# A change to a kernel

A Trainium2 kernel in raw Bass. Each change is traced through the code before it is run; then its result is given, and at the end why.

## The inputs

From the reference program:

~~~python
kernel_name = 'mk_sandwich_d1_jaxref_r4_07a4d1'
_drawn_inputs = setup_inputs
def setup_inputs(seed: int=0):
    np.random.seed(seed)
    _w = jnp.asarray
    def _L0_attn_setup():
        import jax, jax.numpy as jnp
        import numpy as np
        from jax import lax
        BLOCK_LEN = 128
        NEG_INF = -1000000000.0
        key = jax.random.key(seed)
        ks = jax.random.split(key, 8)
        N, L, Dm = (2, 2048, 1024)
        W, H, dh = (256, 16, 64)
        s = lambda fan: 1.0 / np.sqrt(fan)
        return {'inputs': jax.random.normal(ks[0], (N, L, Dm), jnp.float32), 'conv_w': jax.random.normal(ks[1], (3, Dm, 3 * W), jnp.float32) * s(3 * Dm), 'conv_b': jnp.zeros((3 * W,), jnp.float32), 'wq': jax.random.normal(ks[2], (W, H, dh), jnp.float32) * s(W), 'bq': jnp.zeros((H, dh), jnp.float32), 'wk': jax.random.normal(ks[3], (W, H, dh), jnp.float32) * s(W), 'bk': jnp.zeros((H, dh), jnp.float32), 'wv': jax.random.normal(ks[4], (W, H, dh), jnp.float32) * s(W), 'bv': jnp.zeros((H, dh), jnp.float32), 'wo': jax.random.normal(ks[5], (H, dh, W), jnp.float32) * s(H * dh), 'bo': jnp.zeros((W,), jnp.float32), 'proj_w': jax.random.normal(ks[6], (W, Dm), jnp.float32) * s(W), 'proj_b': jnp.zeros((Dm,), jnp.float32)}
    _L0_attn_in = _L0_attn_setup()
    def _L0_ffn_setup():
        import jax, jax.numpy as jnp
        import numpy as np
        LORA_R = 16
        SCALE = 16.0 / np.sqrt(16.0)
        NUM_EXPERTS = 4
        TOP_K = 2
        IN_F = 1024
        OUT_F = 1024
        key = jax.random.key(seed)
        k_x, k_a, k_b, k_r = jax.random.split(key, 4)
        x = jax.random.normal(k_x, (2, 512, IN_F), dtype=jnp.float32)
        A = jax.random.normal(k_a, (NUM_EXPERTS, LORA_R, IN_F), dtype=jnp.float32) * (1.0 / np.sqrt(IN_F))
        B = jax.random.normal(k_b, (NUM_EXPERTS, OUT_F, LORA_R), dtype=jnp.float32) * 0.02
        Wr = jax.random.normal(k_r, (NUM_EXPERTS, IN_F), dtype=jnp.float32) * 0.02
        return {'x': x, 'A': A, 'B': B, 'Wr': Wr}
    _L0_ffn_in = _L0_ffn_setup()
    _d = {'L0_attn_inputs': _L0_attn_in['inputs'], 'L0_attn_conv_w': _L0_attn_in['conv_w'], 'L0_attn_conv_b': _L0_attn_in['conv_b'], 'L0_attn_wq': _L0_attn_in['wq'], 'L0_attn_bq': _L0_attn_in['bq'], 'L0_attn_wk': _L0_attn_in['wk'], 'L0_attn_bk': _L0_attn_in['bk'], 'L0_attn_wv': _L0_attn_in['wv'], 'L0_attn_bv': _L0_attn_in['bv'], 'L0_attn_wo': _L0_attn_in['wo'], 'L0_attn_bo': _L0_attn_in['bo'], 'L0_attn_proj_w': _L0_attn_in['proj_w'], 'L0_attn_proj_b': _L0_attn_in['proj_b'], 'L0_ffn_A': _L0_ffn_in['A'], 'L0_ffn_B': _L0_ffn_in['B'], 'L0_ffn_Wr': _L0_ffn_in['Wr']}
    _x0 = _d['L0_attn_inputs']
    _d['L0_attn_inputs'] = jax.random.normal(jax.random.fold_in(jax.random.key(seed), 1), (4, 512, 1024), dtype=_x0.dtype)
    del _x0
    return _d
def setup_inputs(seed=0):
    import zlib
    import numpy as np
    out = dict(_drawn_inputs(seed))
    spreads = {'L0_attn_conv_b': (0.0, 0.1),
     'L0_attn_bq': (0.0, 0.1),
     'L0_attn_bk': (0.0, 0.1),
     'L0_attn_bv': (0.0, 0.1),
     'L0_attn_bo': (0.0, 0.1),
     'L0_attn_proj_b': (0.0, 0.1)}
    factors = {}
    for name, (base, spread) in spreads.items():
        noise = np.random.default_rng([zlib.crc32(name.encode()), seed]).standard_normal(out[name].shape)
        drawn = base * np.exp(spread * noise) if base else spread * noise
        out[name] = jnp.asarray(drawn.astype(out[name].dtype))
    for name, factor in factors.items():
        out[name] = (out[name] * factor).astype(out[name].dtype)
    return out
~~~

## The kernel

This version passes the check below. Parts that the changes do not touch are left out, as marked.

~~~python
import concourse.bass as bass
from concourse import mybir
from contextlib import ExitStack
F32 = mybir.dt.float32
I32 = mybir.dt.int32
F32R = mybir.dt.float32r
ALU = mybir.AluOpType
ACT = mybir.ActivationFunctionType
AX = mybir.AxisListType
P = 128
NB, L, D = 4, 512, 1024
TB = L // P
KD = D // P
W = 256
KW = W // P
NC = 3 * KW
C_ORDER = [4, 5, 0, 1, 2, 3]
TAPS = 3
FILT = 4
J_ORDER = [0, 3, 1, 2]
L2 = L // 2
H, DH = 16, 64
HP = H // 2
E, R = 4, 16
ER = E * R
# ... lines 26 to 30 left out
QK_SCALE = 1.0 / DH ** 0.5
NEG_INF = -1e9 / QK_SCALE
CHUNK = 512
# ... lines 34 to 41 stand in the diff
        self.sem, self.where, self.items, self.count = sem, where, [], 0
    def wait(self, *name):
        assert name in self.where, name
        self.items.append(("wait", name))
    def do(self, ins, *names):
        if names:
            self.count += 1
            for n in names:
                assert n not in self.where, n
                self.where[n] = (self.sem, self.count)
        self.items.append(("do", ins, self.sem if names else None, 1))
    def dma(self, out, in_, sem, counts, *names):
        counts[sem.name] = counts.get(sem.name, 0) + 16
        for n in names:
            self.where[n] = (sem, counts[sem.name])
        self.items.append(("do", lambda e: e.dma_start(out, in_), sem, 16))
    def emit(self, eng):
        seen = {}
        for item in self.items:
            if item[0] == "wait":
                sem, value = self.where[item[1]]
                if seen.get(sem.name, 0) < value:
                    eng.wait_ge(sem, value)
                    seen[sem.name] = value
# ... lines 66 to 69 left out
def build(nc, x, conv_w, wq, wk, wv, wo, proj_w, biases, proj_b, aw, b_t, out):
    with ExitStack() as ctx:
        def sb(name, shape, dt=F32):
            return ctx.enter_context(nc.sbuf_tensor(name, shape, dt))
        def sem(name):
            return ctx.enter_context(nc.semaphore(name))
        ident = sb("ident", [P, P])
        mask = sb("mask", [P, P])
        bias = sb("bias", [P, NC + 3 * HP + KW])
        conv_bias = lambda c: bias[:, c:c + 1]
        head_bias = lambda j, h: bias[:, NC + j * HP + h:NC + j * HP + h + 1]
        out_bias = lambda m: bias[:, NC + 3 * HP + m:NC + 3 * HP + m + 1]
# ... lines 82 to 88 stand in the diff
        filt = sb("filt", [P, FILT, L2])
        f_hi = sb("f_hi", [P, KD, FILT, L2], F32R)
        f_lo = sb("f_lo", [P, KD, FILT, L2], F32R)
        c_hi = sb("c_hi", [P, NC, L], F32R)
        c_lo = sb("c_lo", [P, NC, L], F32R)
        q_t = sb("q_t", [P, L])
        k_t = sb("k_t", [P, L])
        v = sb("v", [P, TB, H * DH])
        prob = sb("prob", [P, 2, TB, P])
        prob_t = sb("prob_t", [P, 2, TB * P])
        top = sb("top", [P, 2, TB])
        ntop = sb("ntop", [P, 2, TB])
        total = sb("total", [P, 2, TB])
        rtotal = sb("rtotal", [P, 2, TB])
# ... lines 103 to 106 left out
        work = [sb(f"work{t}", [P, D]) for t in range(TB)]
        y = [v[:, t, :] for t in range(TB)]
        x3_t = prob_t[:, :, :].rearrange("p g (k n) -> p (g k) n", n=P)
        m12 = q_t[:, :].rearrange("p (j n) -> p j n", j=2)
# ... lines 111 to 116 stand in the diff
        stats = sb("stats", [P, TB, 2, nc.vector.BN_STATS_DIM])
        varh = sb("varh", [P, TB])
        newton = sb("newton", [P, TB])
        PR = 2
        logits = sb("logits", [P, PR, E])
        above = sb("above", [P, PR, E, E])
        tied = sb("tied", [P, PR, E, E])
        before = sb("before", [P, PR, E, E])
# ... lines 125 to 129 left out
        mid = sb("mid", [P, PR, ER])
        mid2 = sb("mid2", [P, PR, 2 * ER], F32R)
# ... lines 132 to 141 left out
        where, counts = {}, {}
        pe = Queue(sem("pe_steps"), where)
        act = Queue(sem("act_steps"), where)
        dve = Queue(sem("dve_steps"), where)
# ... lines 146 to 152 stand in the diff
        s_small = sem("s_small")
        s_lora = sem("s_lora")
        links = [0]
# ... lines 156 to 161 left out
        def mm3(dst, w_h, w_l, m_h, m_l, start, stop, *names):
            mm(dst, w_h, m_h, start, False)
            mm(dst, w_h, m_l, False, False)
            mm(dst, w_l, m_h, False, stop, *names)
        uses = dict.fromkeys(banks_of, 0)
        def take(kind):
            n = uses[kind]
            uses[kind] = n + 1
            if n >= 2:
                pe.wait(kind + " read", n - 2)
            return n, banks_of[kind][n % 2]
        def drained(kind):
            for n in range(max(uses[kind] - 2, 0), uses[kind]):
                pe.wait(kind + " read", n)
        summed = nc.dram_tensor("summed_filters", (NC, 2, HALVES, P, CHUNK), F32, kind="Internal").ap()
        def tap_half(tap, c, half):
            rows = slice(half * HALF * P, (half + 1) * HALF * P)
            return conv_w[tap, rows, c * P:(c + 1) * P].rearrange("(k p) n -> p k n", p=P)
        chunks = []
        def conv_chunk(b, c, j, half):
            if j == 0:
                parts = [(0, tap_half(0, c, half))]
            elif j == 3:
                parts = [(0, tap_half(2, c, half))]
            else:
                parts = [(0, summed[c, j - 1, half].rearrange("p (k n) -> p k n", k=HALF))] if b else []
# ... lines 188 to 192 left out
        def plan_chunks(order):
            for name in order:
# ... lines 195 to 200 left out
                    chunks.append((name, CHUNK, [(0, row_tile(proj_w, name[4], name[3] * 512, 512))]))
                elif kind == "qk":
                    chunks.append((name, CHUNK, [(j * KW * P, columns_of(w, name[2] * P, P)) for j, w in enumerate((wq, wk))]))
# ... lines 204 to 273 stand in the diff
            pe.wait("split hi", k)
            pe.wait("split lo", k)
            return k, w_hi[k % SPLIT_SLOTS], w_lo[k % SPLIT_SLOTS]
# ... lines 277 to 305 left out
        def inverse_std(norm, b, t0, n):
            mv, rr, nmr = norms[norm]
            ts = slice(t0, t0 + n)
            for t in range(t0, t0 + n):
                dve.wait("stats", norm, b, t, 1)
            for t in range(t0, t0 + n):
                (link if t == t0 + n - 1 else dve.do)(lambda e, t=t: e.bn_aggr(mv[:, t, :], stats[:, t, :, :]))
            r, h, u = rr[:, ts], varh[:, ts], newton[:, ts]
            link(lambda e: e.tensor_scalar(h, mv[:, ts, 1], EPS, 0.5, ALU.add, ALU.mult))
            link(lambda e: e.tensor_scalar(r.bitcast(I32), h.bitcast(I32), -0.5, GUESS, ALU.mult, ALU.add))
            for _ in range(NEWTON_STEPS):
                link(lambda e: e.tensor_tensor(u, r, r, ALU.mult))
                link(lambda e: e.tensor_tensor(u, u, h, ALU.mult))
                link(lambda e: e.scalar_tensor_tensor(out=r, in0=u, scalar=1.5, in1=r, op0=ALU.subtract, op1=ALU.mult))
            dve.do(lambda e: e.scalar_tensor_tensor(out=nmr[:, ts], in0=mv[:, ts, 0], scalar=-1.0, in1=r,
                                                    op0=ALU.mult, op1=ALU.mult), (norm, b, t0, "std"))
        def scale_row(norm, b, t0, t, dst, src, *names):
            _, rr, nmr = norms[norm]
            act.wait(norm, b, t0, "std")
            act.do(lambda e: e.activation(dst, src, ACT.Identity, bias=nmr[:, t:t + 1], scale=rr[:, t:t + 1]), *names)
        def row_stats(norm, b, t, halves):
            for i, half in enumerate(halves):
                dve.do(lambda e, i=i, half=half: e.bn_stats(stats[:, t, i, :], half), ("stats", norm, b, t, i))
        def load_x(b, t):
# ... lines 330 to 335 stand in the diff
                row_stats("ln1", b, t, [work[t][:, 0:512], work[t][:, 512:1024]])
            inverse_std("ln1", b, 0, TB)
            for t in range(TB):
                scale_row("ln1", b, 0, t, work[t][:, :], work[t][:, :], ("ln1", b, t))
        def turn_x(b, kt):
            i = kt % 2
            buf = v[:, 0, :].rearrange("p (j n) -> p j n", j=FILT) if b == 0 and i else filt[:, :, :]
            pe.wait("ident")
            n, dst = take("turn")
            for t in range(TB):
                pe.wait("ln1", b, t)
                names = [("x turned", b, kt)] if t == TB - 1 else []
                pe.do(lambda e, t=t: e.transpose(dst[:, t * P:(t + 1) * P], work[t][:, kt * P:(kt + 1) * P], ident[:, :]), *names)
            act.wait("x turned", b, kt)
            if b or kt >= 2:
                for j in range(FILT):
                    act.wait("filt", *back(KD, b, kt, 2), j)
            act.do(lambda e: e.activation(xt[i][:, 1:L + 1], dst[:, :], ACT.Copy), ("xt", b, kt), ("turn read", n))
# ... lines 354 to 360 stand in the diff
                    eng.wait("f lo", *back(KD, b, kt, 1))
# ... lines 362 to 367 stand in the diff
                act.wait("filt", b, kt, j)
            act.do(lambda e: e.activation(f_hi[:, kt, :, :], buf, ACT.Copy), ("f hi", b, kt))
            dve.wait("f hi", b, kt)
            dve.do(lambda e: e.tensor_tensor(f_lo[:, kt, :, :], buf, f_hi[:, kt, :, :].bitcast(F32), ALU.subtract),
                   ("f lo", b, kt))
        def back(size, b, i, by):
            return divmod(b * size + i - by, size)
        def conv(b, turn, slot):
            c, j, half = C_ORDER[turn], J_ORDER[slot // HALVES], slot % HALVES
            outer_bank, inner_bank = conv_banks[turn % 2]
            if slot == 0:
                if turn >= 2:
                    pe.wait("conv read", b, turn - 2)
                elif turn == 1:
                    drained("stream")
                elif b:
                    for g in range(2):
                        pe.wait("scores read", b - 1, HP - 1, g)
            acc = outer_bank[:, (j // 3) * L2:(j // 3 + 1) * L2] if j in (0, 3) else inner_bank[:, (j - 1) * L2:j * L2]
            k, wh, wl = use_chunk("conv", b, c, j, half)
            for i in range(HALF):
                kt = half * HALF + i
                pe.wait("f lo", b, kt)
                last = half == HALVES - 1 and i == HALF - 1
                names = [("chunk used", k)] if i == HALF - 1 else []
                names += [("conv", b, c)] if last and slot == SLOTS - 1 else []
                cols = slice(i * P, (i + 1) * P)
                mm3(acc, wh[:, cols], wl[:, cols], f_hi[:, kt, j, :], f_lo[:, kt, j, :], half == 0 and i == 0, last, *names)
# ... lines 396 to 432 stand in the diff
            dve.wait("hi of", *done)
            names = [done] + ([("stream read", n)] if n is not None else [])
            dve.do(lambda e: e.scalar_tensor_tensor(out=lo, in0=acc, scalar=bias_col, in1=hi.bitcast(F32),
                                                    op0=ALU.add, op1=ALU.subtract), *names)
        def project_v(b, n, t):
            if n == 0 and t == 0:
                pe.wait("conv read", b, NC - 2)
            u, acc = take("v")
            toks = slice(t * P, (t + 1) * P)
            for kt in range(KW):
                k, wh, wl = use_chunk("v", b, n, kt)
# ... lines 444 to 448 left out
            act.wait("v full", b, n, t)
            if b:
# ... lines 451 to 479 stand in the diff
            for g in range(2):
                rows = slice(g * DH, (g + 1) * DH)
                pe.wait("qk sb", b, h, 0)
                pe.wait("qk sb", b, h, 1)
                if h:
                    pe.wait("scores read", b, h - 1, g)
# ... lines 486 to 489 left out
            for g in range(2):
                dve.wait("scores", b, h, g)
                if h:
                    dve.wait("prob turned", b, h - 1, g)
                for t in range(TB):
                    dve.do(lambda e, g=g, t=t: e.tensor_tensor_reduce(
                        prob[:, g, t, :], score_banks[g][:, t * P:(t + 1) * P], mask[:, :], 1.0, NEG_INF * 4,
                        ALU.add, ALU.max, top[:, g, t:t + 1]), *([("scores read", b, h, g)] if t == TB - 1 else []))
# ... lines 498 to 518 stand in the diff
                pe.wait("prob", b, h, g)
                for t in range(TB):
                    pe.do(lambda e, g=g, t=t, dst=dst: e.transpose(dst[:, t * P:(t + 1) * P], prob[:, g, t, :], ident[:, :]),
                          *([("prob turned", b, h, g)] if t == TB - 1 else []))
                dve.wait("prob turned", b, h, g)
                if h:
                    dve.wait("pv part", b, h - 1, g)
                dve.do(lambda e, g=g, dst=dst: e.tensor_copy(prob_t[:, g, :], dst[:, :]), ("prob t", b, h, g), ("turn read", n))
        def attend(b, h):
            n, acc = take("stream")
            for g in range(2):
                pe.wait("prob t", b, h, g)
# ... lines 531 to 540 left out
        def project_wo(b, h):
            if h == 0:
                drained("side")
            k, wh, wl = use_chunk("wo", b, h)
            pe.wait("o", b, h)
            for m in range(KW):
                cols = slice(m * P, (m + 1) * P)
# ... lines 548 to 553 left out
        def load_residual(b, t):
            if b + 1 < NB:
                sp.wait("x turned", b + 1, KD - 1)
            sp.dma(work[t][:, :], x[b * TB + t], s_work[t], counts, ("residual", b, t))
        def project_out(b, t0, n):
            for t in (t0, t0 + 1):
                u, acc = take("side")
                toks = slice(t * P, (t + 1) * P)
                for kt in range(KW):
                    k, wh, wl = use_chunk("proj", b, t0, n, kt)
                    pe.wait("po", b, kt)
# ... lines 565 to 591 stand in the diff
                n, dst = take("turn")
                for i in range(4):
# ... lines 594 to 596 left out
                act.wait("x3 turned", b, t, half)
                if t:
                    act.wait("mid", b, t - 1)
# ... lines 600 to 605 stand in the diff
            for kt in range(KD):
# ... lines 607 to 615 stand in the diff
            other = logits[:, :, :].rearrange("p t (o j) -> p t o j", o=1).broadcast_to(wide)
            spread = lambda a, n: a[:, :].rearrange("p (t o) -> p t o", o=1).broadcast_to([P, PR, n])
            dve.wait("logits", b, t0 + 1)
# ... lines 619 to 640 left out
        def turn_mid(b, t0):
            n, dst = take("turn")
            pe.wait("mid2", b, t0)
# ... lines 644 to 646 left out
            act.wait("mid turned", b, t0)
            act.do(lambda e: e.activation(mid_t[:, :, :], dst[:, 0:PR * P].rearrange("p (t n) -> p t n", n=P), ACT.Copy),
                   ("mid_t", b, t0), ("turn read", n))
        def lora_out(b, t):
            pe.wait("mid_t", b, t - t % PR)
            pe.wait("lora lo")
            accs = []
            for j in range(2):
                u, acc = take("side")
                accs.append((u, acc))
# ... lines 657 to 684 stand in the diff
        def chunk_order():
            names = []
# ... lines 687 to 705 left out
            names.extend(("proj", NB - 1, t0, n, kt) for t0 in (0, 2) for n in range(2) for kt in range(KW))
            return names
# ... lines 708 to 718 stand in the diff
        plan_chunks(order)
        number.update((name, k) for k, name in enumerate(order))
# ... lines 721 to 734 stand in the diff
        dve.wait("before", E - 1)
        pe.wait("small")
        for t in range(TB):
            sp.wait("x turned", 0, KD - 1)
            load_x(1, t)
        done = 0
        for b in range(NB):
            conv_chunks(b, done, ALL)
# ... lines 743 to 766 stand in the diff
            finish_wo(b)
            for t in range(TB):
                load_residual(b, t)
        b = NB - 1
        for t0 in (0, 2):
# ... lines 772 to 786 stand in the diff
            block.tensor(pe.emit)
            block.scalar(act.emit)
# ... lines 789 to 817 left out
~~~

## The check

Each version is built for the chip and then run in the instruction-level simulator with its race detector on. The run must end, and the outputs must be finite and agree with the reference within bounds. A version can fail by a data race, a semaphore race, a deadlock, NaN or inf, wrong values, a read of memory that it has not written, or a refusal by the build. The simulator fills memory that was never written with NaN and refuses most reads of bytes that still belong to an earlier tile.

## Change 1, to the kernel above

~~~diff
--- before.py
+++ after.py
@@ -34,8 +34,10 @@
 HALF = CHUNK // P
 HALVES = KD // HALF
 SLOTS = FILT * HALVES
-RAW_SLOTS, SPLIT_SLOTS = 4, 5
-LEAD = 3
+RAW_SLOTS, SPLIT_SLOTS = 5, 6
+SUM_LEAD = 1
+LOW_TURN = {True: 2, False: 3}
+LEAD = 4
 LAG = 3
 class Queue:
     def __init__(self, sem, where):
@@ -82,7 +84,7 @@
         projb = sb("projb", [P, D])
         aw_sb = sb("aw_sb", [P, KD, ER + E])
         lora_b = [sb(f"lora_b{i}", [P, D], F32R) for i in range(2)]
-        raw = [sb(f"raw{i}", [P, CHUNK]) for i in range(RAW_SLOTS)]
+        raw_slots = [sb(f"raw{i}", [P, CHUNK]) for i in range(RAW_SLOTS)]
         w_hi = [sb(f"w_hi{i}", [P, CHUNK], F32R) for i in range(SPLIT_SLOTS)]
         w_lo = [sb(f"w_lo{i}", [P, CHUNK], F32R) for i in range(SPLIT_SLOTS)]
         xt = [sb(f"xt{i}", [P, L + 2]) for i in range(2)]
@@ -111,6 +113,8 @@
         m12_sums = k_t[:, :].rearrange("p (j n) -> p j n", j=2)
         conv_out = prob[:, 0, :, :].rearrange("p t n -> p (t n)")
         tap1, outer, inner = v[:, 1, :], v[:, 2, :], v[:, 3, :]
+        sums = [v[:, 0, :], filt[:, :, :].rearrange("p j n -> p (j n)")]
+        sums = [s[:, a:a + CHUNK] for s in sums for a in (0, CHUNK)]
         norms = {}
         for name in ("ln1", "ln2", "ln3", "ln4"):
             norms[name] = (sb(name + "_mv", [P, TB, 2]), sb(name + "_r", [P, TB]), sb(name + "_nmr", [P, TB]))
@@ -146,7 +150,7 @@
         pool = Queue(sem("pool_steps"), where)
         sp = Queue(sem("sp_steps"), where)
         s_raw = [sem(f"s_raw{i}") for i in range(RAW_SLOTS)]
-        s_store = [sem(f"s_store{i}") for i in range(RAW_SLOTS)]
+        s_store = [sem(f"s_store{i}") for i in range(len(sums))]
         s_work = [sem(f"s_work{t}") for t in range(TB)]
         s_out = [sem(f"s_out{t}") for t in range(TB)]
         s_tap1 = sem("s_tap1")
@@ -204,70 +208,104 @@
                 elif kind == "wo":
                     chunks.append((name, KW * P, [(0, row_tile(wo, name[2], 0, KW * P))]))
         number = {}
-        loaded, split = [0], [0]
-        def free_raw(queue, k):
-            j = k - RAW_SLOTS
-            if j >= 0:
-                queue.wait("split hi", j)
-                queue.wait("split lo", j)
-                name = chunks[j][0]
-                if name[0] == "conv" and name[1] == 0:
-                    _, _, c, f, half = name
-                    queue.wait(*(("outer", c, half) if f in (0, 3) else ("summed stored", c, f, half)))
-        def load_chunks(upto):
-            while loaded[0] <= min(upto, len(chunks) - 1):
+        loaded, split, summed_upto = [0], [0], [0]
+        raw, in_raw, summing = {}, [], []
+        clock, pending = [0], []
+        def later(ticks, step):
+            pending.append((clock[0] + ticks, step))
+        def tick():
+            clock[0] += 1
+            due = [p for p in pending if p[0] <= clock[0]]
+            pending[:] = [p for p in pending if p[0] > clock[0]]
+            for _, step in due:
+                step()
+        def settle():
+            while pending:
+                tick()
+        def load_chunks():
+            while loaded[0] < len(chunks):
                 k = loaded[0]
+                name, _, parts = chunks[k]
+                if parts:
+                    n = len(in_raw)
+                    last = in_raw[n - RAW_SLOTS] if n >= RAW_SLOTS else None
+                    if last is not None and ("split lo", last) not in where:
+                        break
+                    if name[:2] == ("conv", 0) and name[3:] == (0, 0) and not tap1_free(name[2]):
+                        break
+                    if last is not None:
+                        sp.wait("split hi", last)
+                        sp.wait("split lo", last)
+                        if chunks[last][0][:2] == ("conv", 0):
+                            sp.wait("kept", last)
+                    in_raw.append(k)
+                    slot = raw[k] = raw_slots[n % RAW_SLOTS]
+                    for at, src in parts:
+                        kt, cols = src.shape[1], src.shape[2]
+                        sp.dma(slot[:, at:at + kt * cols].rearrange("p (k n) -> p k n", k=kt), src,
+                               s_raw[n % RAW_SLOTS], counts, ("raw", k))
                 loaded[0] += 1
-                name, _, parts = chunks[k]
-                slot = raw[k % RAW_SLOTS]
-                if parts:
-                    free_raw(sp, k)
-                    for at, src in parts:
-                        kt, n = src.shape[1], src.shape[2]
-                        sp.dma(slot[:, at:at + kt * n].rearrange("p (k n) -> p k n", k=kt), src,
-                               s_raw[k % RAW_SLOTS], counts, ("raw", k))
-                if name[0] == "conv" and name[1] == 0:
-                    sum_filters(k, *name[2:])
+                if name[:2] == ("conv", 0) and name[3:] == (0, 0):
+                    load_tap1(name[2])
+        def tap1_free(c):
+            return c == C_ORDER[0] or ("inner", C_ORDER[C_ORDER.index(c) - 1]) in where
+        def load_tap1(c):
+            if c != C_ORDER[0]:
+                sp.wait("inner", C_ORDER[C_ORDER.index(c) - 1])
+            for h in range(HALVES):
+                sp.dma(tap1[:, h * CHUNK:(h + 1) * CHUNK].rearrange("p (k n) -> p k n", k=HALF), tap_half(1, c, h),
+                       s_tap1, counts, ("tap1", c))
         def sum_filters(k, c, j, half):
-            slot = raw[k % RAW_SLOTS]
             cols = slice(half * CHUNK, (half + 1) * CHUNK)
-            if j == 0 and half == 0:
-                for h in range(HALVES):
-                    if c != C_ORDER[0]:
-                        sp.wait("inner", C_ORDER[C_ORDER.index(c) - 1])
-                    sp.dma(tap1[:, h * CHUNK:(h + 1) * CHUNK].rearrange("p (k n) -> p k n", k=HALF), tap_half(1, c, h),
-                           s_tap1, counts, ("tap1", c))
-            if j == 3:
-                k0 = number["conv", 0, c, 0, half]
-                dve.wait("raw", k0)
+            if j == 0:
                 dve.wait("raw", k)
-                dve.do(lambda e: e.tensor_tensor(outer[:, cols], raw[k0 % RAW_SLOTS][:, :], slot[:, :], ALU.add),
-                       ("outer", c, half))
+                if summing:
+                    dve.wait("raw", summing[-1])
+                dve.do(lambda e: e.tensor_copy(outer[:, cols], raw[k][:, :]), ("kept", k))
+            elif j == 3:
+                dve.wait("raw", k)
+                dve.wait("kept", number["conv", 0, c, 0, half])
+                dve.do(lambda e: e.tensor_tensor(outer[:, cols], outer[:, cols], raw[k][:, :], ALU.add), ("outer", c, half), ("kept", k))
                 if half == HALVES - 1:
                     dve.wait("tap1", c)
                     dve.do(lambda e: e.tensor_scalar(inner, tap1, 0.5, None, ALU.mult), ("inner", c))
-            if j in (1, 2):
-                free_raw(dve, k)
+            else:
+                s = len(summing)
+                summing.append(k)
+                dst = sums[s % len(sums)]
+                raw[k] = dst
+                if s >= len(sums):
+                    for reader in ("kept", "split hi", "split lo"):
+                        dve.wait(reader, summing[s - len(sums)])
+                else:
+                    for kt in (KD - 2, KD - 1):
+                        dve.wait("f lo", 0, kt)
                 dve.wait("outer", c, half)
                 dve.wait("inner", c)
-                dve.do(lambda e: e.scalar_tensor_tensor(out=slot[:, :], in0=outer[:, cols], scalar=0.5, in1=inner[:, cols],
+                dve.do(lambda e: e.scalar_tensor_tensor(out=dst, in0=outer[:, cols], scalar=0.5, in1=inner[:, cols],
                                                         op0=ALU.mult, op1=ALU.add if j == 1 else ALU.subtract), ("raw", k))
                 sp.wait("raw", k)
-                sp.dma(summed[c, j - 1, half], slot[:, :], s_store[k % RAW_SLOTS], counts, ("summed stored", c, j, half))
+                sp.dma(summed[c, j - 1, half], dst, s_store[s % len(sums)], counts, ("kept", k))
         def split_chunks(upto):
+            load_chunks()
+            while summed_upto[0] <= min(upto + SUM_LEAD, len(chunks) - 1):
+                k = summed_upto[0]
+                summed_upto[0] += 1
+                if chunks[k][0][:2] == ("conv", 0):
+                    sum_filters(k, *chunks[k][0][2:])
             while split[0] <= min(upto, len(chunks) - 1):
                 k = split[0]
                 split[0] += 1
-                load_chunks(k + RAW_SLOTS - 1)
                 name, n, _ = chunks[k]
-                src, hi, lo = raw[k % RAW_SLOTS][:, 0:n], w_hi[k % SPLIT_SLOTS][:, 0:n], w_lo[k % SPLIT_SLOTS][:, 0:n]
-                low = dve if name[0] == "conv" and name[1] and k % 4 == 0 else pool
-                act.wait("raw", k)
+                src, hi, lo = raw[k][:, 0:n], w_hi[k % SPLIT_SLOTS][:, 0:n], w_lo[k % SPLIT_SLOTS][:, 0:n]
                 if k >= SPLIT_SLOTS:
                     act.wait("chunk used", k - SPLIT_SLOTS)
+                low = dve if k % LOW_TURN[name[0] == "conv"] == 0 else pool
+                act.wait("raw", k)
                 act.do(lambda e, hi=hi, src=src: e.activation(hi, src, ACT.Copy), ("split hi", k))
                 low.wait("split hi", k)
                 low.do(lambda e, lo=lo, hi=hi, src=src: e.tensor_tensor(lo, src, hi.bitcast(F32), ALU.subtract), ("split lo", k))
+                load_chunks()
         def use_chunk(*name):
             k = number[name]
             split_chunks(k + LEAD)
@@ -330,6 +368,9 @@
             if b >= 2:
                 sp.wait("stored", b - 2, t)
             sp.dma(work[t][:, :], x[b * TB + t], s_work[t], counts, ("x", b, t))
+        def next_x(b, t):
+            if b + 2 < NB:
+                load_x(b + 2, t)
         def ln1(b):
             for t in range(TB):
                 dve.wait("x", b, t)
@@ -354,7 +395,7 @@
             d = [xt[i][:, a:a + L - 1:2] for a in range(4)]
             terms = [(0, 2, ALU.subtract), (1, 2, ALU.add), (2, 1, ALU.subtract), (1, 3, ALU.subtract)]
             for j, (p, q, op) in enumerate(terms):
-                eng = dve if b == 0 and j >= 2 else pool
+                eng = dve if j >= 2 else pool
                 eng.wait("xt", b, kt)
                 eng.wait("pad", i, L + 1)
                 if b and (b > 1 or kt):
@@ -362,6 +403,8 @@
                 elif b or kt >= 2:
                     eng.wait("f lo", *back(KD, b, kt, 2))
                 eng.do(lambda e, j=j, p=p, q=q, op=op: e.tensor_tensor(buf[:, j, :], d[p], d[q], op), ("filt", b, kt, j))
+        def split_x(b, kt):
+            buf = v[:, 0, :].rearrange("p (j n) -> p j n", j=FILT) if b == 0 and kt % 2 else filt[:, :, :]
             if b:
                 act.wait("conv", b - 1, C_ORDER[-1])
             for j in range(FILT):
@@ -396,37 +439,43 @@
             if slot == SLOTS - 1:
                 combine(b, turn, c, outer_bank, inner_bank)
         def combine(b, turn, c, outer_bank, inner_bank):
-            act.wait("conv", b, c)
-            if turn:
-                act.wait("m12 sums", b, C_ORDER[turn - 1], 1)
-            elif b:
-                act.wait("scores", b - 1, HP - 1, 1)
-            act.do(lambda e: e.activation(m12, inner_bank[:, :].rearrange("p (j n) -> p j n", j=2), ACT.Copy), ("m12", b, c))
-            if turn:
-                pool.wait("conv read", b, turn - 1)
-            pool.wait("m12", b, c)
-            for i, op in enumerate((ALU.add, ALU.subtract)):
-                pool.do(lambda e, i=i, op=op: e.tensor_tensor(m12_sums[:, i, :], m12[:, 0, :], m12[:, 1, :], op),
-                        ("m12 sums", b, c, i))
-            if turn:
-                dve.wait("c", b, C_ORDER[turn - 1])
-            elif b:
-                dve.wait("prob turned", b - 1, HP - 1, 1)
-            else:
-                dve.wait("lora lo")
-            dve.wait("small")
-            dve.wait("m12 sums", b, c, 0)
-            dve.do(lambda e: e.scalar_tensor_tensor(out=conv_out[:, 0:L:2], in0=outer_bank[:, 0:L2], scalar=conv_bias(c),
-                                                    in1=m12_sums[:, 0, :], op0=ALU.add, op1=ALU.add), ("even", b, c))
-            dve.wait("m12 sums", b, c, 1)
-            dve.do(lambda e: e.scalar_tensor_tensor(out=conv_out[:, 1:L:2], in0=m12_sums[:, 1, :], scalar=conv_bias(c),
-                                                    in1=outer_bank[:, L2:L], op0=ALU.add, op1=ALU.subtract), ("conv read", b, turn))
-            if b:
-                act.wait(*(("qk", b - 1, HP - 1) if c < 2 * KW else ("v full", b - 1, 1, TB - 1)))
-            act.wait("conv read", b, turn)
-            act.do(lambda e: e.activation(c_hi[:, c, :], conv_out, ACT.Copy), ("c hi", b, c))
-            dve.wait("c hi", b, c)
-            dve.do(lambda e: e.tensor_tensor(c_lo[:, c, :], conv_out, c_hi[:, c, :].bitcast(F32), ALU.subtract), ("c", b, c))
+            def out_of_psum():
+                act.wait("conv", b, c)
+                if turn:
+                    act.wait("m12 sums", b, C_ORDER[turn - 1], 1)
+                elif b:
+                    act.wait("scores", b - 1, HP - 1, 1)
+                act.do(lambda e: e.activation(m12, inner_bank[:, :].rearrange("p (j n) -> p j n", j=2), ACT.Copy), ("m12", b, c))
+                if turn:
+                    pool.wait("conv read", b, turn - 1)
+                pool.wait("m12", b, c)
+                for i, op in enumerate((ALU.add, ALU.subtract)):
+                    pool.do(lambda e, i=i, op=op: e.tensor_tensor(m12_sums[:, i, :], m12[:, 0, :], m12[:, 1, :], op),
+                            ("m12 sums", b, c, i))
+            def add_up():
+                if turn:
+                    dve.wait("c", b, C_ORDER[turn - 1])
+                elif b:
+                    dve.wait("prob turned", b - 1, HP - 1, 1)
+                else:
+                    dve.wait("lora lo")
+                dve.wait("small")
+                dve.wait("m12 sums", b, c, 0)
+                dve.do(lambda e: e.scalar_tensor_tensor(out=conv_out[:, 0:L:2], in0=outer_bank[:, 0:L2], scalar=conv_bias(c),
+                                                        in1=m12_sums[:, 0, :], op0=ALU.add, op1=ALU.add), ("even", b, c))
+                dve.wait("m12 sums", b, c, 1)
+                dve.do(lambda e: e.scalar_tensor_tensor(out=conv_out[:, 1:L:2], in0=m12_sums[:, 1, :], scalar=conv_bias(c),
+                                                        in1=outer_bank[:, L2:L], op0=ALU.add, op1=ALU.subtract), ("conv read", b, turn))
+            def split_up():
+                if b:
+                    act.wait(*(("qk", b - 1, HP - 1) if c < 2 * KW else ("v full", b - 1, 1, TB - 1)))
+                act.wait("conv read", b, turn)
+                act.do(lambda e: e.activation(c_hi[:, c, :], conv_out, ACT.Copy), ("c hi", b, c))
+                dve.wait("c hi", b, c)
+                dve.do(lambda e: e.tensor_tensor(c_lo[:, c, :], conv_out, c_hi[:, c, :].bitcast(F32), ALU.subtract), ("c", b, c))
+            later(1, out_of_psum)
+            later(2, add_up)
+            later(3, split_up)
         def split_out(n, acc, hi, lo, bias_col, ready, done):
             act.wait(*ready)
             act.do(lambda e: e.activation(hi, acc, ACT.Identity, bias=bias_col), ("hi of",) + done)
@@ -451,29 +500,28 @@
                 act.wait("moe out", b - 1, t)
             act.do(lambda e: e.activation(v[:, t, n * 512:(n + 1) * 512], acc[:, :], ACT.Copy),
                    ("v", b, n, t), ("v read", u))
-        def project_qk(b, h):
+        def project_qk(b, h, j):
             if h == 0:
                 pe.wait("conv read", b, NC - 1)
             k, wh, wl = use_chunk("qk", b, h)
-            for j, dst in enumerate((q_t, k_t)):
-                n, acc = take("stream")
-                for kt in range(KW):
-                    c = j * KW + kt
-                    pe.wait("c", b, c)
-                    cols = slice((j * KW + kt) * P, (j * KW + kt + 1) * P)
-                    names = [("qk part", b, h, j)] if kt == KW - 1 else []
-                    names += [("qk", b, h), ("chunk used", k)] if kt == KW - 1 and j == 1 else []
-                    mm3(acc[:, :], wh[:, cols], wl[:, cols], c_hi[:, c, :], c_lo[:, c, :], kt == 0, kt == KW - 1, *names)
-                eng = dve if j else act
-                eng.wait("qk part", b, h, j)
-                if h:
-                    eng.wait("scores", b, h - 1, 1)
-                if j:
-                    dve.do(lambda e, acc=acc: e.tensor_scalar(k_t[:, :], acc[:, :], head_bias(1, h), None, ALU.add),
-                           ("qk sb", b, h, 1), ("stream read", n))
-                else:
-                    act.do(lambda e, acc=acc: e.activation(q_t[:, :], acc[:, :], ACT.Identity, bias=head_bias(0, h)),
-                           ("qk sb", b, h, 0), ("stream read", n))
+            n, acc = take("stream")
+            for kt in range(KW):
+                c = j * KW + kt
+                pe.wait("c", b, c)
+                cols = slice((j * KW + kt) * P, (j * KW + kt + 1) * P)
+                names = [("qk part", b, h, j)] if kt == KW - 1 else []
+                names += [("qk", b, h), ("chunk used", k)] if kt == KW - 1 and j == 1 else []
+                mm3(acc[:, :], wh[:, cols], wl[:, cols], c_hi[:, c, :], c_lo[:, c, :], kt == 0, kt == KW - 1, *names)
+            eng = dve if j else act
+            eng.wait("qk part", b, h, j)
+            if h:
+                eng.wait("scores", b, h - 1, 1)
+            if j:
+                dve.do(lambda e: e.tensor_scalar(k_t[:, :], acc[:, :], head_bias(1, h), None, ALU.add),
+                       ("qk sb", b, h, 1), ("stream read", n))
+            else:
+                act.do(lambda e: e.activation(q_t[:, :], acc[:, :], ACT.Identity, bias=head_bias(0, h)),
+                       ("qk sb", b, h, 0), ("stream read", n))
         def scores(b, h):
             if h == 0:
                 drained("v")
@@ -498,21 +546,20 @@
                 dve.wait("scores read", b, h, g)
                 dve.do(lambda e, g=g: e.tensor_scalar(ntop[:, g, :], top[:, g, :], -QK_SCALE, None, ALU.mult),
                        ("ntop", b, h, g))
-                act.wait("ntop", b, h, g)
-                for t in range(TB):
-                    act.do(lambda e, g=g, t=t: e.activation(prob[:, g, t, :], prob[:, g, t, :], ACT.Exp,
-                                                            bias=ntop[:, g, t:t + 1], scale=QK_SCALE,
-                                                            accum_out=total[:, g, t:t + 1]),
-                           *([("exp", b, h, g)] if t == TB - 1 else []))
-        def probabilities(b, h):
-            for g in range(2):
-                dve.wait("exp", b, h, g)
-                dve.do(lambda e, g=g: e.reciprocal(rtotal[:, g, :], total[:, g, :]), ("rtotal", b, h, g))
-                pool.wait("rtotal", b, h, g)
-                pool.do(lambda e, g=g: e.tensor_tensor(
-                    prob[:, g, :, :], prob[:, g, :, :],
-                    rtotal[:, g, :].rearrange("p (t o) -> p t o", o=1).broadcast_to([P, TB, P]), ALU.mult),
-                    ("prob", b, h, g))
+        def probabilities(b, h, g):
+            act.wait("ntop", b, h, g)
+            for t in range(TB):
+                act.do(lambda e, t=t: e.activation(prob[:, g, t, :], prob[:, g, t, :], ACT.Exp,
+                                                   bias=ntop[:, g, t:t + 1], scale=QK_SCALE,
+                                                   accum_out=total[:, g, t:t + 1]),
+                       *([("exp", b, h, g)] if t == TB - 1 else []))
+            dve.wait("exp", b, h, g)
+            dve.do(lambda e: e.reciprocal(rtotal[:, g, :], total[:, g, :]), ("rtotal", b, h, g))
+            pool.wait("rtotal", b, h, g)
+            pool.do(lambda e: e.tensor_tensor(
+                prob[:, g, :, :], prob[:, g, :, :],
+                rtotal[:, g, :].rearrange("p (t o) -> p t o", o=1).broadcast_to([P, TB, P]), ALU.mult),
+                ("prob", b, h, g))
         def turn_prob(b, h):
             for g in range(2):
                 n, dst = take("turn")
@@ -565,27 +612,33 @@
                     names = [("proj", b, t, n)] if kt == KW - 1 else []
                     names += [("chunk used", k)] if t == t0 + 1 else []
                     mm3(acc[:, :], po_hi[:, kt, toks], po_lo[:, kt, toks], wh[:, :], wl[:, :], kt == 0, kt == KW - 1, *names)
-                dve.wait("proj", b, t, n)
-                dve.wait("pv", b, HP - 1)
-                half = y[t][:, n * 512:(n + 1) * 512]
-                dve.do(lambda e, half=half, acc=acc: e.tensor_tensor(half, acc[:, :], projb[:, n * 512:(n + 1) * 512], ALU.add),
-                       ("attn out", b, t, n), ("side read", u))
-                dve.wait("attn out", b, t, n)
-                dve.do(lambda e, half=half, t=t: e.bn_stats(stats[:, t, n, :], half), ("stats", "ln2", b, t, n))
+                add_proj_bias(b, t, n, u, acc)
+        def add_proj_bias(b, t, n, u, acc):
+            dve.wait("proj", b, t, n)
+            dve.wait("pv", b, HP - 1)
+            half = y[t][:, n * 512:(n + 1) * 512]
+            dve.do(lambda e: e.tensor_tensor(half, acc[:, :], projb[:, n * 512:(n + 1) * 512], ALU.add),
+                   ("attn out", b, t, n), ("side read", u))
+            dve.wait("attn out", b, t, n)
+            dve.do(lambda e: e.bn_stats(stats[:, t, n, :], half), ("stats", "ln2", b, t, n))
         def add_norm2(b, t0):
             inverse_std("ln2", b, t0, PR)
-            for t in (t0, t0 + 1):
-                scale_row("ln2", b, t0, t, y[t], y[t], ("ln2", b, t))
-                pool.wait("residual", b, t)
-                pool.wait("ln2", b, t)
-                pool.do(lambda e, t=t: e.tensor_tensor(work[t][:, :], work[t][:, :], y[t], ALU.add), ("x1", b, t))
+            def add_up():
+                for t in (t0, t0 + 1):
+                    scale_row("ln2", b, t0, t, y[t], y[t], ("ln2", b, t))
+                    pool.wait("residual", b, t)
+                    pool.wait("ln2", b, t)
+                    pool.do(lambda e, t=t: e.tensor_tensor(work[t][:, :], work[t][:, :], y[t], ALU.add), ("x1", b, t))
+            later(1, add_up)
         def norm3(b, t0):
             for t in (t0, t0 + 1):
                 dve.wait("x1", b, t)
                 row_stats("ln3", b, t, [work[t][:, 0:512], work[t][:, 512:1024]])
             inverse_std("ln3", b, t0, PR)
-            for t in (t0, t0 + 1):
-                scale_row("ln3", b, t0, t, y[t], work[t][:, :], ("ln3", b, t))
+            def scale():
+                for t in (t0, t0 + 1):
+                    scale_row("ln3", b, t0, t, y[t], work[t][:, :], ("ln3", b, t))
+            later(3, scale)
         def lora_mid(b, t):
             pe.wait("ln3", b, t)
             for half in range(2):
@@ -600,6 +653,9 @@
                 act.do(lambda e, half=half, dst=dst: e.activation(x3_t[:, half * 4:(half + 1) * 4, :],
                                                                   dst[:, :].rearrange("p (k n) -> p k n", n=P), ACT.Copy),
                        ("x3_t", b, t, half), ("turn read", n))
+        def back_pair(b, t):
+            n, i = back(TB // PR, b, t // PR, 1)
+            return n, i * PR
         def lora_mid2(b, t):
             i = t % PR
             n, acc = take("side")
@@ -607,9 +663,13 @@
                 pe.wait("x3_t", b, t, kt // 4)
                 mm(acc[:, 0:ER + E], x3_t[:, kt, :], aw_sb[:, kt, :], kt == 0, kt == KD - 1,
                    *([("mid", b, t)] if kt == KD - 1 else []))
-            dve.wait("mid", b, t)
-            dve.do(lambda e: e.tensor_copy(mid[:, i, :], acc[:, 0:ER]))
-            dve.do(lambda e: e.tensor_copy(logits[:, i, :], acc[:, ER:ER + E]), ("logits", b, t), ("side read", n))
+            def out_of_psum():
+                dve.wait("mid", b, t)
+                if (b, t) >= (0, PR):
+                    dve.wait("mid2", *back_pair(b, t))
+                dve.do(lambda e: e.tensor_copy(mid[:, i, :], acc[:, 0:ER]))
+                dve.do(lambda e: e.tensor_copy(logits[:, i, :], acc[:, ER:ER + E]), ("logits", b, t), ("side read", n))
+            later(1, out_of_psum)
         def gates(b, t0):
             wide = [P, PR, E, E]
             own = logits[:, :, :].rearrange("p t (i o) -> p t i o", o=1).broadcast_to(wide)
@@ -657,28 +717,36 @@
                 cols = slice(j * 512, (j + 1) * 512)
                 mm(acc[:, :], mid_t[:, t % PR, :], lora_b[0][:, cols], True, False)
                 mm(acc[:, :], mid_t[:, t % PR, :], lora_b[1][:, cols], False, True, ("delta", b, t, j))
-            for j, (u, acc) in enumerate(accs):
-                dve.wait("delta", b, t, j)
-                dve.do(lambda e, j=j, acc=acc: e.bn_stats(stats[:, t, j, :], acc[:, :]), ("stats", "ln4", b, t, j))
-            inverse_std("ln4", b, t, 1)
-            for j, (u, acc) in enumerate(accs):
-                scale_row("ln4", b, t, t, y[t][:, j * 512:(j + 1) * 512], acc[:, :], ("ln4", b, t, j), ("side read", u))
-            pool.wait("ln4", b, t, 1)
-            pool.do(lambda e: e.tensor_tensor(work[t][:, :], work[t][:, :], y[t], ALU.add), ("moe out", b, t))
-            sp.wait("moe out", b, t)
-            sp.dma(out[b * TB + t], work[t][:, :], s_out[t], counts, ("stored", b, t))
+            def measure():
+                for j, (u, acc) in enumerate(accs):
+                    dve.wait("delta", b, t, j)
+                    dve.do(lambda e, j=j, acc=acc: e.bn_stats(stats[:, t, j, :], acc[:, :]), ("stats", "ln4", b, t, j))
+                inverse_std("ln4", b, t, 1)
+            def scale():
+                for j, (u, acc) in enumerate(accs):
+                    scale_row("ln4", b, t, t, y[t][:, j * 512:(j + 1) * 512], acc[:, :], ("ln4", b, t, j), ("side read", u))
+                pool.wait("ln4", b, t, 1)
+                pool.do(lambda e: e.tensor_tensor(work[t][:, :], work[t][:, :], y[t], ALU.add), ("moe out", b, t))
+                later(2, store)
+            def store():
+                sp.wait("moe out", b, t)
+                sp.dma(out[b * TB + t], work[t][:, :], s_out[t], counts, ("stored", b, t))
+            measure()
+            later(2, scale)
+        SIDE = [
+            (9, project_out, 0, 0), (10, project_out, 0, 1), (11, add_norm2, 0),
+            (12, project_out, 2, 0), (13, project_out, 2, 1), (14, add_norm2, 2),
+            (16, norm3, 0), (19, norm3, 2),
+            (21, lora_mid, 0), (22, lora_mid2, 0), (23, lora_mid, 1), (24, lora_mid2, 1),
+            (25, lora_mid, 2), (26, gates, 0), (27, lora_mid2, 2), (28, lora_mid, 3), (29, turn_mid, 0), (30, lora_mid2, 3),
+            (31, lora_out, 0), (32, gates, 2), (34, lora_out, 1), (35, turn_mid, 2),
+            (37, lora_out, 2), (40, lora_out, 3),
+            (37, next_x, 0), (40, next_x, 1), (43, next_x, 2), (46, next_x, 3),
+        ]
         def side(b):
             plan = {}
-            for i, t0 in enumerate((0, 2)):
-                steps = [
-                    (9 + 3 * i, project_out, (b, t0, 0)), (10 + 3 * i, project_out, (b, t0, 1)),
-                    (11 + 3 * i, add_norm2, (b, t0)), (15 + 3 * i, norm3, (b, t0)),
-                    (20 + 8 * i, lora_mid, (b, t0)), (21 + 8 * i, lora_mid2, (b, t0)),
-                    (22 + 8 * i, lora_mid, (b, t0 + 1)), (23 + 8 * i, lora_mid2, (b, t0 + 1)), (23 + 8 * i, gates, (b, t0)),
-                    (27 + 8 * i, turn_mid, (b, t0)), (28 + 8 * i, lora_out, (b, t0)), (31 + 8 * i, lora_out, (b, t0 + 1)),
-                ]
-                for s, f, args in steps:
-                    plan.setdefault(s, []).append((f, args))
+            for s, f, *args in SIDE:
+                plan.setdefault(s, []).append((f, (b, *args)))
             return plan
         FILL = {HP: 3, HP + 1: 2, HP + 2: 3}
         ALL = NC * SLOTS
@@ -708,11 +776,8 @@
         def conv_chunks(b, a, z):
             plan = side(b - 1) if b else {}
             for s in range(a, z):
+                tick()
                 conv(b, s // SLOTS, s % SLOTS)
-                if b and s == 41:
-                    if b + 1 < NB:
-                        for t in range(TB):
-                            load_x(b + 1, t)
                 for f, args in plan.get(s, []):
                     f(*args)
         order = chunk_order()
@@ -721,14 +786,17 @@
         for t in range(TB):
             load_x(0, t)
         constants()
-        load_chunks(2)
+        load_chunks()
         setup()
         ln1(0)
         act.wait("small")
         for kt in range(KD):
             turn_x(0, kt)
+            if kt:
+                split_x(0, kt - 1)
             if kt == 0:
                 split_chunks(1)
+        split_x(0, KD - 1)
         lora_weights()
         dve.wait("small")
         dve.wait("mask")
@@ -743,24 +811,31 @@
             done = 0
             for n in range(2):
                 for t in range(TB):
+                    tick()
                     project_v(b, n, t)
                 if n == 0 and b + 1 < NB:
                     ln1(b + 1)
+            settle()
             for i in range(HP + LAG):
                 if 2 <= i < HP + 2:
                     turn_prob(b, i - 2)
+                if 1 <= i <= HP and b + 1 < NB:
+                    split_x(b + 1, i - 1)
                 if i >= LAG:
                     project_wo(b, i - LAG)
                 if 1 <= i <= HP:
                     scores(b, i - 1)
+                    probabilities(b, i - 1, 0)
+                if i < HP:
+                    project_qk(b, i, 0)
+                if 1 <= i <= HP:
+                    probabilities(b, i - 1, 1)
+                if i < HP:
+                    project_qk(b, i, 1)
                 if 2 <= i < HP + 2:
                     attend(b, i - 2)
-                if 1 <= i <= HP:
-                    probabilities(b, i - 1)
-                if i < HP:
-                    project_qk(b, i)
-                    if b + 1 < NB:
-                        turn_x(b + 1, i)
+                if i < HP and b + 1 < NB:
+                    turn_x(b + 1, i)
                 if b + 1 < NB and i in FILL:
                     conv_chunks(b + 1, done, done + FILL[i])
                     done += FILL[i]
@@ -772,15 +847,19 @@
             project_out(b, t0, 0)
             project_out(b, t0, 1)
             add_norm2(b, t0)
+            settle()
         for t0 in (0, 2):
             norm3(b, t0)
+            settle()
             for t in (t0, t0 + 1):
                 lora_mid(b, t)
                 lora_mid2(b, t)
+            settle()
             gates(b, t0)
             turn_mid(b, t0)
             for t in (t0, t0 + 1):
                 lora_out(b, t)
+                settle()
         for t in range(TB):
             sp.wait("stored", b, t)
         with nc.Block() as block:
~~~

### Trace

1. Hunks in order.
- Constants: raw slots 4 to 5, split slots 5 to 6, `LEAD` 4, new `SUM_LEAD` and `LOW_TURN`.
- `raw` becomes `raw_slots`.
- `sums`: four [P, 512] views over `v[:, 0, :]` and `filt`; `s_store` gets one semaphore per view.
- Loader: `load_chunks`, `load_tap1`, `sum_filters` and `split_chunks` are rewritten, `free_raw` goes, and "summed stored" becomes ("kept", k). `later`/`tick`/`settle` delay parts.
- `next_x` and `split_x` are carved out; `eng = dve if j >= 2` for every b.
- `combine` is split into three delayed steps.
- `project_qk` takes j; `probabilities` takes g and the Exp.
- Norms, LoRA and the store are delayed; the `SIDE` table replaces the arithmetic plan; the driver loops follow.

2. Space. One raw slot (2 KiB) and two split tiles (4 KiB) per partition are added, and `sums` adds none. Growth is about 6 KiB; the total cannot be formed because several allocations are left out.

3. First trips of the loader. Chunk order for one c is j = 0, 3, 1, 2 with two halves each, so chunks 0..3 carry DMAs and 4..7 are sums with `parts` empty at b = 0. `load_chunks()` loads 0..3, counts 4..7, and stops at chunk 8 on `tap1_free`. `split_chunks(1)` sums 0, 1, 2 and splits 0, 1. The first use calls `split_chunks(4)`: sums 3, 4, 5, so ("inner", 4) exists; after that chunk 8 loads as n = 4, and 9 as n = 5 with last = 0, whose "split lo" and "kept" exist. Chunk 16 is n = 8 with last = 3, long split. Every name asserted by `wait` is already in `where`.

4. Could SP and DVE block one another here? SP holds `sp.wait("raw", 4)` ahead of chunk 8's load. Sum 4 on DVE needs "outer" and "inner" (loads 0..3 and tap1, issued earlier on SP) and "f lo" of kt 6 and 7, queued before. Nothing it needs sits behind that wait, so there is no cycle.

5. `outer` reuse: `dve.do(... tensor_copy(outer[:, cols], raw[k]...` waits `("raw", summing[-1])`, the last sum of the preceding c, which is the last reader. Adding in place at j = 3 waits "kept" of the j = 0 chunk. That orders `outer`. `inner` follows "outer" of half 1, itself behind those same copies.

6. First write of `sums`: views 0 and 1 lie in `v[:, 0, :]`, which `turn_x` used for odd kt at b = 0; views 2 and 3 lie in `filt`. `dve.wait("f lo", 0, kt)` for kt = 6, 7 covers both buffers, since "f lo" follows "f hi" and these are their only readers.

7. Reuse of `sums`: each c makes 4 sums, so s runs 0..23 and the view is s % 4. At s >= 4, DVE waits "kept", "split hi" and "split lo" of sum s - 4. For s = 4 that is chunk 4, for s = 23 sum 19. The store is `sp.dma(summed[c, j - 1, half], dst, s_store[s % len(sums)], counts, ("kept", k))`, so `s_store[3]` is waited at most at 5 × 16 = 80 while its sixth store brings it to 96.

8. Who waits for the stores of s = 20..23? A "kept" wait appears in three places. In `sum_filters`, j == 3 waits the j = 0 chunk's copy. The reuse branch reaches s - 4 = 19 at most. In `load_chunks`, `sp.wait("kept", last)` takes `last` from `in_raw`, and `in_raw.append(k)` runs only under `if parts:`; sum chunks at b = 0 have no parts, so they never enter. The name is new in this diff, so no untouched line can hold it. The final counts 96 on all four `s_store` semaphores are thus never waited for. The removed `free_raw` did wait "summed stored", on SP, for the chunk four back.

9. What touches those bytes next? Views 2 and 3 (s = 22, 23) are `filt`. `turn_x(1, 0)` writes `filt` in the first head loop: pool j = 0, 1 (the bytes of view 2), DVE j = 2, 3 (view 3). Its waits are "xt", "pad", and at b = 1, kt = 0 the branch `elif b or kt >= 2` with "f lo" of batch 0. None reaches the store. Progress through PE implies "split hi" and "split lo" of chunks 46 and 47, which order the engines' reads, but not the DMA's read of `filt`.

10. The same holds for s = 20, 21 in `v[:, 0, :]`: for t = 0 ACT writes `v[:, t, n * 512:(n + 1) * 512]` after "v full", and at b = 0 there is no further printed wait. That orders it after the PE's conv matmuls, hence after the splits, but not after the stores' completion.

11. DRAM as well: at b >= 1 `parts` for j = 1, 2 read `summed[c, j - 1, half]`. For s <= 19 SP is covered indirectly: `sp.wait("raw", ...)` of sum s + 4 follows DVE's wait on "kept". For c = 3, the last in `C_ORDER`, the load on SP comes after the stores in issue order alone. The Trainium skill's DMA page says that two DMAs through the same queue or engine are not ordered and that only the full semaphore count shows the data landed. Later loads completing therefore prove nothing about these stores.

12. Could timing hide it? Many microseconds separate store and reuse, so values would very likely be right; the race detector, however, needs an ordering edge, and none is printed.

13. Remaining places, briefly. `SIDE`: `add_norm2` for t0 = 2 at slot 14 finishes at tick 15, before `norm3` at 16. "logits" of t = 1 comes at tick 25, gates at 26. `lora_mid2` 2 at slot 27 writes `mid` at tick 28 behind "mid2" of the preceding pair. The `lora_out` calls at 31, 34, 37, 40 scale two ticks later, so "side read" names exist before the next take. The stores come at ticks 35, 38, 41, 44, before `next_x` at 37, 40, 43, 46.

14. Delayed `combine`: the turn ending at slot 47 is finished by project_v's ticks and `settle()` before `project_qk` waits "c". `project_qk` at j = 0 still waits "scores" of the preceding head before overwriting `q_t`. Exp for g follows "ntop" of that g. These hold.

15. Weighing: the last four filter-sum stores have no waiter, and three later accesses (ACT on `v[:, 0, :]`, pool and DVE on `filt`, SP loads of `summed` for c = 3) meet them unordered on every schedule. ACT's first write of `v[:, 0, :]` in batch 0 would be met first. Wrong values are possible only if a store is very late. The expected outcome is a reported data race.

Verdict before the run: it fails with a data race (chance of passing: 12 in 100).

### Result

The version passed the check.

## Why change 1 passed

A near version failed with a data race:

~~~text
RaceCondition: Single-core race (core 0)
WRITE(v) without proper synchronization with prior op READ(v) which is DVE instruction #61, but this WRITE is only synchronized with DVE instructions through #60.
Prior Instruction I-7284 : DVE TensorScalarPtr out=[dt.float32@filt_set+512:[[1024, 128], [1, 512]]] in=[dt.float32@v_set+2560:[[4096, 128], [1, 512]], 0.5, dt.float32@v_set+3584:[[4096, 128], [1, 512]]] op0=AluOpType.mult reverse0=False op1=AluOpType.subtract reverse1=False apply_transpose=False is_tensor_scalar_addr=False is_scalar_tensor_tensor=True is_tensor_tensor_scan=False negate_second_output=False  update:S[dve_steps]++1
[cut]
~~~

From that version to this one:

~~~diff
--- before.py
+++ after.py
@@ -260,4 +260,6 @@
             if j == 0:
                 dve.wait("raw", k)
+                if summing:
+                    dve.wait("raw", summing[-1])
                 dve.do(lambda e: e.tensor_copy(outer[:, cols], raw[k][:, :]), ("kept", k))
             elif j == 3:
@@ -652,4 +654,7 @@
                                                                   dst[:, :].rearrange("p (k n) -> p k n", n=P), ACT.Copy),
                        ("x3_t", b, t, half), ("turn read", n))
+        def back_pair(b, t):
+            n, i = back(TB // PR, b, t // PR, 1)
+            return n, i * PR
         def lora_mid2(b, t):
             i = t % PR
@@ -661,4 +666,6 @@
             def out_of_psum():
                 dve.wait("mid", b, t)
+                if (b, t) >= (0, PR):
+                    dve.wait("mid2", *back_pair(b, t))
                 dve.do(lambda e: e.tensor_copy(mid[:, i, :], acc[:, 0:ER]))
                 dve.do(lambda e: e.tensor_copy(logits[:, i, :], acc[:, ER:ER + E]), ("logits", b, t), ("side read", n))
~~~

The easiest place to break is `outer`, which is `v[:, 2, :]` and is now filled by `tensor_copy(outer[:, cols], raw[k][:, :])` while the preceding column block's sums may still be reading it on the same engine. The copy's own `dve.wait("raw", k)` covers its source but not the last of those sums. `dve.wait("raw", summing[-1])` orders it behind the last sum.

The near version lacks that wait. Its message names a DVE read of `v_set+2560` (half 1 of `outer`) and `v_set+3584` (half 1 of `inner`), with a subtract into `filt_set+512`: sum s = 3, chunk 7. The write, cut from the message, is likely chunk 9's copy. That program order on DVE is not enough for this write after a read is the message's rule; the Vector page asks for a semaphore only for a read after a write.

The same edit added `dve.wait("mid2", *back_pair(b, t))`, which guards `mid` and `logits`; no message shows that pair.

The stores of s = 20 to 23 do lack a waiter. Likely the detector credits DMA order on SP's queue: `use_chunk` on chunk 49 splits to 53, so ACT waits `("raw", 53)`, loaded after those stores, before writing `v`. This takes 48 to 51 as the v chunks; the order's lines are left out. The DMA page says that a semaphore increment lands only after every earlier write from its engine, but also that a later DMA on fewer engines says nothing of the others and that a shared queue is no substitute for the semaphore, so the chip is not settled.

The trace in hindsight. Steps 9 to 12 went wrong in what they drew from the missing wait on ("kept", k), and step 15 and the verdict repeat it. That the last four stores have no waiter is right, and the passing version still has it. What was assumed is step 12's "needs an ordering edge, and none is printed".

Step 10 stopped at "after the splits" and never ran `split_chunks(k + LEAD)`. Using chunk 49 puts `act.wait("raw", 53)` on ACT ahead of the `v` write. Chunk 53 is n = 29, loaded only after chunk 48's split, by which time all four stores stand earlier on SP's queue. `turn_x(1, 0)` comes later still. So an indirect path exists, which holds if a later DMA's completion vouches for earlier ones.

Step 11 rejected that by the DMA page, but its "prove nothing" is too strong: the same page says that when a later descriptor on an engine's queue completes, earlier ones there have finished reading, which is what the overwrites of `v` and `filt` need. The passing check suggests that the detector accepts that path. Step 5 closed the real risk with the right line.

To carry over. When a buffer gains a new writer on the engine that also reads it, look for a wait on the last reader. When a DMA has no waiter, also trace later loads on its queue, and keep the checker's likely view apart from the DMA page's rule.
